# The tail of the mixture-of-experts phase: the last expert's down projection and its addition to the residual

A Trainium2 kernel in raw Bass, reviewed for correctness before it was run.

## The reference

~~~python
import numpy as np
import jax
import jax.numpy as jnp
def _softmax(x, axis=-1):
    return jax.nn.softmax(x, axis=axis)
def _gelu(x):
    return jax.nn.gelu(x, approximate=True)
def _silu(x):
    return jax.nn.silu(x)
def _sigmoid(x):
    return jax.nn.sigmoid(x)
def _layernorm(x, axis=-1, eps=1e-05):
    m = jnp.mean(x, axis=axis, keepdims=True)
    v = jnp.var(x, axis=axis, keepdims=True)
    return (x - m) / jnp.sqrt(v + eps)
def _scatter_add(tgt, idx, src, axis=0):
    return tgt.at[idx].add(src)
def _segment_sum(src, seg, n):
    return jax.ops.segment_sum(src, seg, n)
kernel_name = 'mk_perceiver_d1_seqx_r8_eabc8b'
def setup_inputs(seed: int=0):
    np.random.seed(seed)
    _w = jnp.asarray
    def _rec_inputs():
        import jax
        import jax.numpy as jnp
        _rk = jax.random.key(seed)
        x = -0.0003929 + 0.9999 * jax.random.normal(jax.random.fold_in(_rk, 1), (2, 128, 256), jnp.float32)
        _lenS = 128 - jax.random.randint(jax.random.fold_in(_rk, 7), (2,), 0, max(1, 128 // 4) + 1, jnp.int32)
        _lenS2 = 2048 - jax.random.randint(jax.random.fold_in(_rk, 8), (2,), 0, max(1, 2048 // 4) + 1, jnp.int32)
        _ctx_1024P = jax.random.normal(jax.random.fold_in(_rk, 11), (2, 16, 128), jnp.float32)
        _ctx_1024c = jax.random.dirichlet(jax.random.fold_in(_rk, 511), 0.3 * jnp.ones((16,), jnp.float32), (2, 2048))
        _ctx_1024t = jnp.einsum('bsk,bkd->bsd', _ctx_1024c, _ctx_1024P)
        _ctx_1024t = _ctx_1024t * jax.lax.rsqrt(jnp.mean(jnp.square(_ctx_1024t)) + 1e-12) * 0.953939
        ctx_1024 = -0.000494167 + 1.00018 * (_ctx_1024t + 0.3 * jax.random.normal(jax.random.fold_in(_rk, 611), (2, 2048, 128), jnp.float32))
        _validS = jnp.arange(128)[None, :] < _lenS[:, None]
        _validS2 = jnp.arange(2048)[None, :] < _lenS2[:, None]
        _causal = jnp.tril(jnp.ones((128, 128), dtype=bool))
        mask_BxS2_bf1 = jnp.ones((2, 2048), dtype=bool)
        return (x, ctx_1024, mask_BxS2_bf1)
    x, ctx_1024, mask_BxS2_bf1 = _rec_inputs()
    def _L0_xattn_setup():
        import jax, jax.numpy as jnp
        import numpy as np
        N_HEADS = 16
        N_KV_HEADS = 8
        HEAD_DIM = 128
        D_TEXT = 256
        D_VISION = 128
        GROUPS = N_HEADS // N_KV_HEADS
        key = jax.random.key(seed)
        ks = jax.random.split(key, 6)
        B, T_text, T_vis = (4, 256, 72)
        text_hidden = jax.random.normal(ks[0], (B, T_text, D_TEXT), dtype=jnp.float32)
        vision_tokens = jax.random.normal(ks[1], (B, T_vis, D_VISION), dtype=jnp.float32)
        vision_mask = jnp.ones((B, T_vis), dtype=bool)
        s = 0.02
        Wq = jax.random.normal(ks[2], (D_TEXT, N_HEADS * HEAD_DIM), dtype=jnp.float32) * s
        Wk = jax.random.normal(ks[3], (D_VISION, N_KV_HEADS * HEAD_DIM), dtype=jnp.float32) * s
        Wv = jax.random.normal(ks[4], (D_VISION, N_KV_HEADS * HEAD_DIM), dtype=jnp.float32) * s
        Wo = jax.random.normal(ks[5], (N_HEADS * HEAD_DIM, D_TEXT), dtype=jnp.float32) * s
        return {'text_hidden': text_hidden, 'vision_tokens': vision_tokens, 'vision_mask': vision_mask, 'Wq': Wq, 'Wk': Wk, 'Wv': Wv, 'Wo': Wo}
    _L0_xattn_all = _L0_xattn_setup()
    _L0_xattn_in = {k: v for k, v in _L0_xattn_all.items() if k in ('Wq', 'Wk', 'Wv', 'Wo')}
    del _L0_xattn_all
    def _L0_attn_setup():
        import jax, jax.numpy as jnp
        import numpy as np
        B, SQ, HIDDEN = (2, 256, 256)
        HEADS, GROUPS, KVC = (16, 4, 128)
        HPG = HEADS // GROUPS
        LAYER_INDEX = 1
        SCALE = KVC ** (-0.5)
        key = jax.random.key(seed)
        k1, k2, k3, k4 = jax.random.split(key, 4)
        return {'x': jax.random.normal(k1, (B, SQ, HIDDEN), jnp.float32), 'w_q': jax.random.normal(k2, (HIDDEN, HEADS * KVC), jnp.float32) * 0.02, 'w_kv': jax.random.normal(k3, (HIDDEN, 2 * GROUPS * KVC), jnp.float32) * 0.02, 'w_dense': jax.random.normal(k4, (HEADS * KVC, HIDDEN), jnp.float32) * 0.02}
    _L0_attn_all = _L0_attn_setup()
    _L0_attn_in = {k: v for k, v in _L0_attn_all.items() if k in ('w_q', 'w_kv', 'w_dense')}
    del _L0_attn_all
    def _L0_ffn_setup():
        import jax, jax.numpy as jnp
        import numpy as np
        B, S, H = (1, 128, 256)
        F = 128
        E = 16
        K = 2
        NS = 1
        ROUTE_SCALE = 1.0
        key = jax.random.key(seed)
        ks = jax.random.split(key, 8)
        def w(k, shape, fan_in):
            return jax.random.normal(k, shape, jnp.float32) * fan_in ** (-0.5)
        return {'hidden_states': jax.random.normal(ks[0], (B, S, H), jnp.float32), 'gate_w': w(ks[1], (H, E), H), 'expert_bias': jnp.zeros((E,), jnp.float32), 'shared_gate_w': w(ks[2], (H, F * NS), H), 'shared_up_w': w(ks[3], (H, F * NS), H), 'shared_down_w': w(ks[4], (F * NS, H), F * NS), 'experts_gate_up': w(ks[5], (E, H, 2 * F), H), 'experts_down': w(ks[6], (E, F, H), F)}
    _L0_ffn_all = _L0_ffn_setup()
    _L0_ffn_in = {k: v for k, v in _L0_ffn_all.items() if k in ('gate_w', 'expert_bias', 'shared_gate_w', 'shared_up_w', 'shared_down_w', 'experts_gate_up', 'experts_down')}
    del _L0_ffn_all
    return {'x': x, 'ctx_1024': ctx_1024, 'mask_BxS2_bf1': mask_BxS2_bf1, 'L0_xattn_Wq': _L0_xattn_in['Wq'], 'L0_xattn_Wk': _L0_xattn_in['Wk'], 'L0_xattn_Wv': _L0_xattn_in['Wv'], 'L0_xattn_Wo': _L0_xattn_in['Wo'], 'L0_attn_w_q': _L0_attn_in['w_q'], 'L0_attn_w_kv': _L0_attn_in['w_kv'], 'L0_attn_w_dense': _L0_attn_in['w_dense'], 'L0_ffn_gate_w': _L0_ffn_in['gate_w'], 'L0_ffn_expert_bias': _L0_ffn_in['expert_bias'], 'L0_ffn_shared_gate_w': _L0_ffn_in['shared_gate_w'], 'L0_ffn_shared_up_w': _L0_ffn_in['shared_up_w'], 'L0_ffn_shared_down_w': _L0_ffn_in['shared_down_w'], 'L0_ffn_experts_gate_up': _L0_ffn_in['experts_gate_up'], 'L0_ffn_experts_down': _L0_ffn_in['experts_down']}
def reference(x, ctx_1024, mask_BxS2_bf1, L0_xattn_Wq, L0_xattn_Wk, L0_xattn_Wv, L0_xattn_Wo, L0_attn_w_q, L0_attn_w_kv, L0_attn_w_dense, L0_ffn_gate_w, L0_ffn_expert_bias, L0_ffn_shared_gate_w, L0_ffn_shared_up_w, L0_ffn_shared_down_w, L0_ffn_experts_gate_up, L0_ffn_experts_down):
    import jax
    import jax.numpy as jnp
    def _L0_xattn_ref(text_hidden, vision_tokens, vision_mask, Wq, Wk, Wv, Wo):
        import jax, jax.numpy as jnp
        import numpy as np
        N_HEADS = 16
        N_KV_HEADS = 8
        HEAD_DIM = 128
        D_TEXT = 256
        D_VISION = 128
        GROUPS = N_HEADS // N_KV_HEADS
        B, T_text, _ = text_hidden.shape
        T_vis = vision_tokens.shape[1]
        scale = jnp.float32(np.sqrt(HEAD_DIM))
        q = (text_hidden @ Wq).reshape(B, T_text, N_HEADS, HEAD_DIM).transpose(0, 2, 1, 3)
        k = (vision_tokens @ Wk).reshape(B, T_vis, N_KV_HEADS, HEAD_DIM).transpose(0, 2, 1, 3)
        v = (vision_tokens @ Wv).reshape(B, T_vis, N_KV_HEADS, HEAD_DIM).transpose(0, 2, 1, 3)
        k = jnp.repeat(k, GROUPS, axis=1)
        v = jnp.repeat(v, GROUPS, axis=1)
        scores = jnp.einsum('bhtd,bhsd->bhts', q, k) / scale
        mask = vision_mask[:, None, None, :]
        scores = jnp.where(mask, scores, -jnp.inf)
        attn = jax.nn.softmax(scores, axis=-1)
        attn = jnp.nan_to_num(attn, nan=0.0)
        out = jnp.einsum('bhts,bhsd->bhtd', attn, v)
        out = out.transpose(0, 2, 1, 3).reshape(B, T_text, N_HEADS * HEAD_DIM)
        return out @ Wo
    def _L0_attn_ref(x, w_q, w_kv, w_dense):
        import jax, jax.numpy as jnp
        import numpy as np
        B, SQ, HIDDEN = (2, 256, 256)
        HEADS, GROUPS, KVC = (16, 4, 128)
        HPG = HEADS // GROUPS
        LAYER_INDEX = 1
        SCALE = KVC ** (-0.5)
        b, sq, _ = x.shape
        sk = sq
        q = jnp.einsum('bsh,he->bse', x, w_q).reshape(b, sq, GROUPS, HPG, KVC)
        kv = jnp.einsum('bsh,he->bse', x, w_kv)
        k, v = jnp.split(kv, 2, axis=-1)
        k = k.reshape(b, sk, GROUPS, KVC)
        v = v.reshape(b, sk, GROUPS, KVC)
        scores = jnp.einsum('bqgpd,bkgd->bgqpk', q, k) * (SCALE / LAYER_INDEX)
        scores = scores.astype(jnp.float32) * LAYER_INDEX
        causal = jnp.arange(sq)[:, None] >= jnp.arange(sk)[None, :]
        scores = jnp.where(causal[None, None, :, None, :], scores, -jnp.inf)
        probs = jax.nn.softmax(scores, axis=-1).astype(x.dtype)
        ctx = jnp.einsum('bgqpk,bkgd->bqgpd', probs, v).reshape(b, sq, HEADS * KVC)
        return jnp.einsum('bse,eh->bsh', ctx, w_dense)
    def _L0_ffn_ref(hidden_states, gate_w, expert_bias, shared_gate_w, shared_up_w, shared_down_w, experts_gate_up, experts_down):
        import jax, jax.numpy as jnp
        import numpy as np
        B, S, H = (1, 128, 256)
        F = 128
        E = 16
        K = 2
        NS = 1
        ROUTE_SCALE = 1.0
        b, s, h = hidden_states.shape
        x = hidden_states.reshape(-1, h)
        T = x.shape[0]
        router_logits = (x @ gate_w).astype(jnp.float32)
        scores = jax.nn.sigmoid(router_logits)
        _, selected = jax.lax.top_k(scores + expert_bias[None, :], K)
        top_scores = jnp.take_along_axis(scores, selected, axis=1)
        top_scores = top_scores / (top_scores.sum(-1, keepdims=True) + 1e-20)
        top_scores = top_scores * ROUTE_SCALE
        shared = jax.nn.silu(x @ shared_gate_w) * (x @ shared_up_w) @ shared_down_w
        comb = jnp.zeros((T, E), jnp.float32).at[jnp.arange(T)[:, None], selected].add(top_scores)
        routed = jnp.zeros_like(x)
        for e in range(E):
            gu = x @ experts_gate_up[e]
            g, u = jnp.split(gu, 2, axis=-1)
            routed = routed + comb[:, e:e + 1] * (jax.nn.silu(g) * u @ experts_down[e])
        return (shared + routed).reshape(b, s, h)
    x = x + _L0_xattn_ref(_layernorm(x, axis=-1), ctx_1024, mask_BxS2_bf1, L0_xattn_Wq, L0_xattn_Wk, L0_xattn_Wv, L0_xattn_Wo)
    x = x + _L0_attn_ref(_layernorm(x, axis=-1), L0_attn_w_q, L0_attn_w_kv, L0_attn_w_dense)
    x = x + _L0_ffn_ref(_layernorm(x, axis=-1), L0_ffn_gate_w, L0_ffn_expert_bias, L0_ffn_shared_gate_w, L0_ffn_shared_up_w, L0_ffn_shared_down_w, L0_ffn_experts_gate_up, L0_ffn_experts_down)
    return x
_drawn_inputs = setup_inputs
def setup_inputs(seed=0):
    import zlib
    import numpy as np
    out = dict(_drawn_inputs(seed))
    spreads = {'L0_ffn_expert_bias': (0.0, 0.1)}
    factors = {'L0_xattn_Wq': 3.14, 'L0_xattn_Wk': 3.142}
    for name, (base, spread) in spreads.items():
        noise = np.random.default_rng([zlib.crc32(name.encode()), seed]).standard_normal(out[name].shape)
        drawn = base * np.exp(spread * noise) if base else spread * noise
        out[name] = jnp.asarray(drawn.astype(out[name].dtype))
    for name, factor in factors.items():
        out[name] = (out[name] * factor).astype(out[name].dtype)
    return out
~~~

## The kernel before

This version passed the check below.

Parts that the change does not touch are left out, as marked.

~~~python
from contextlib import ExitStack
import concourse.bass as bass
from concourse import mybir
ALU = mybir.AluOpType
ACT = mybir.ActivationFunctionType
AX = mybir.AxisListType
F32 = mybir.dt.float32
F32R = mybir.dt.float32r
U8 = mybir.dt.uint8
P = 128
NEG = -1e38
EPS = 1e-5
def after(eng, sem, value):
    if not isinstance(value, int) or value > 0:
        eng.wait_ge(sem, value)
def perceiver_layer(nc, x, ctx_tokens, key_mask, xq_w, xk_w, xv_w, xo_w, sq_w, skv_w, sd_w,
                    gate_w, expert_bias, sh_gate_w, sh_up_w, sh_down_w, ex_gu_w, ex_down_w, out):
    B, T, H = x.shape
    _, KEYS, VIS = ctx_tokens.shape
    assert B == 2 and T == P and VIS == P and H == 2 * P
    HB = H // P
    XH = xq_w.shape[1] // P
    G = xk_w.shape[1] // P
    J = XH // G
    NBLK = KEYS // P
    CH = 512
    NCH = KEYS // CH
    SCALE = float(P) ** -0.5
    SH = sq_w.shape[1] // P
    R = skv_w.shape[1] // (2 * P)
    HR = SH // R
    E = gate_w.shape[1]
    F = ex_down_w.shape[1]
    RING = 4
    assert J == 2 and NCH == 4 and HR == 4 and F == P and E % RING == 0
    SPU = J * NCH
    STEPS = 2 * SPU
    LAG_T = SPU + 2
    LAG_A = LAG_T + 2
    NT = G * STEPS
    PTR = 4
# ... lines 42 to 52 left out
    with ExitStack() as stack:
        def sb(name, shape, dt=F32):
            return stack.enter_context(nc.sbuf_tensor(name, shape, dt))
        def sem(name):
            return stack.enter_context(nc.semaphore(name))
        resid = sb("resid", [P, B, H])
        xn = sb("xn", [P, B, H])
        xnT_hi = sb("xnT_hi", [P, HB, B * T], F32R)
# ... lines 61 to 99 left out
        ring_gu = sb("ring_gu", [P, RING, HB, 2 * F])
        ring_dn = sb("ring_dn", [P, RING, H])
        gatew = sb("gatew", [P, HB, E])
        gatew_hi = sb("gatew_hi", [P, HB, E], F32R)
# ... lines 104 to 109 left out
        wq2 = ctx_raw[:, 0:1024]
        wkv2 = ctx_raw[:, 1024:1536]
        wd2 = ctx_raw[:, 1536:2560]
        parts_hi = ctxT_hi[:].rearrange("p b k -> p (b k)")
        parts_lo = ctxT_lo[:].rearrange("p b k -> p (b k)")
        wq2_hi, wq2_lo = parts_hi[:, 0:1024], parts_lo[:, 0:1024]
        wk2_hi, wk2_lo = (v[:, 1024:1280].rearrange("p (k e) -> p k e", k=HB) for v in (parts_hi, parts_lo))
        wk2 = wkv2.rearrange("p (k s e) -> p k s e", k=HB, s=2)[:, :, 0, :]
        wv2_raw = wkv2.rearrange("p (k s e) -> p k s e", k=HB, s=2)[:, :, 1, :]
        wv2 = ctx_raw[:, 2560:2816].rearrange("p (k e) -> p k e", k=HB)
        wd2_hi, wd2_lo = parts_hi[:, 1536:2560], parts_lo[:, 1536:2560]
        c2_hi = parts_hi[:, 2560:3584].rearrange("p (b n) -> p b n", b=B)
        c2_lo = parts_lo[:, 2560:3584].rearrange("p (b n) -> p b n", b=B)
        gu_hi, gu_lo = (
            v[:].rearrange("p b i d -> p (b i d)")[:, 0:RING * HB * 2 * F].rearrange("p (s n) -> p s n", s=RING)
            for v in (ctx_hi, ctx_lo))
        dn_hi, dn_lo = (v[:].rearrange("p b i d -> p (b i d)")[:, RING * HB * 2 * F:][:, 0:RING * H]
                        .rearrange("p (s n) -> p s n", s=RING) for v in (ctx_hi, ctx_lo))
        hT_hi, hT_lo = pT_hi[:, :, 0:B * T], pT_lo[:, :, 0:B * T]
        work = probs[:].rearrange("p b j k -> p (b j k)")
        q2T = work[:, 0:1024].rearrange("p (h t) -> p h t", h=HR)
        k2T = work[:, 1024:1280]
        v2 = work[:, 1280:1536].rearrange("p (b d) -> p b d", b=B)
        p2 = work[:, 1536:2560].rearrange("p (b h k) -> p b h k", b=B, h=HR)
        p2T = work[:, 2560:3584].rearrange("p (b n) -> p b n", b=B)
        nm2 = work[:, 4608:4616].rearrange("p (b h) -> p b h", b=B)
        ds2 = work[:, 4624:4632].rearrange("p (b h) -> p b h", b=B)
        rd2 = work[:, 4640:4648].rearrange("p (b h) -> p b h", b=B)
        sg = work[:, 5120:5632].rearrange("p (s t) -> p s t", s=2)
        hT = work[:, 5632:6144].rearrange("p (s t) -> p s t", s=2)
        bank = [stack.enter_context(nc.psum_tensor(f"bank{i}", [P, CH], F32)) for i in range(8)]
        S_BANK, PT_BANK, O_BANK = bank[0:2], bank[2:4], bank[4:6]
        WQK_BANK, QYO_BANK = bank[6], bank[7]
        ld_x = sem("ld_x")
        ld_ctx = [sem(f"ld_ctx{i}") for i in range(B * NCH)]
        ld_mask = [sem(f"ld_mask{b}") for b in range(B)]
        ld_wq, ld_wk, ld_wv, ld_wo = sem("ld_wq"), sem("ld_wk"), sem("ld_wv"), sem("ld_wo")
        consts = sem("consts")
        mask_ready = sem("mask_ready")
        ln_stat, ln_pow, xn_ready = sem("ln_stat"), sem("ln_pow"), sem("xn_ready")
        xnT_psum, xnT_hi_ready, xnT_ready = sem("xnT_psum"), sem("xnT_hi_ready"), sem("xnT_ready")
        xnT_whole = sem("xnT_whole")
        wq_hi_ready, wq_ready = sem("wq_hi_ready"), sem("wq_ready")
        ctxT_psum, ctxT_hi_ready, ctxT_lo_ready = sem("ctxT_psum"), sem("ctxT_hi_ready"), sem("ctxT_lo_ready")
        ctx_hi_ready, ctx_lo_ready = sem("ctx_hi_ready"), sem("ctx_lo_ready")
        wv_hi_ready, wv_ready, wo_hi_ready, wo_ready = (
            sem("wv_hi_ready"), sem("wv_ready"), sem("wo_hi_ready"), sem("wo_ready"))
        wkT_psum, wkT_hi_ready, wkT_ready = sem("wkT_psum"), sem("wkT_hi_ready"), sem("wkT_ready")
        q_psum, q_hi_ready, q_ready = sem("q_psum"), sem("q_hi_ready"), sem("q_ready")
        qk_psum, qk_hi_ready, qk_lo_ready = sem("qk_psum"), sem("qk_hi_ready"), sem("qk_lo_ready")
        scores, masked, negmax_ready, exps = sem("scores"), sem("masked"), sem("negmax_ready"), sem("exps")
        pT_psum, pT_hi_ready, pT_lo_ready = sem("pT_psum"), sem("pT_hi_ready"), sem("pT_lo_ready")
        av = sem("av")
        rden_step = sem("rden_step")
        oT_hi_ready, oT_ready, y_psum, yT_hi_ready, yT_ready, out_psum, added = (
            sem("oT_hi_ready"), sem("oT_ready"), sem("y_psum"), sem("yT_hi_ready"), sem("yT_ready"),
            sem("out_psum"), sem("added"))
        ld_wq2, ld_wkv2, ld_wd2 = sem("ld_wq2"), sem("ld_wkv2"), sem("ld_wd2")
        wq2_hi_ready, wk2_hi_ready, wd2_hi_ready = sem("wq2_hi_ready"), sem("wk2_hi_ready"), sem("wd2_hi_ready")
        wq2_ready, wk2_ready, wd2_ready = sem("wq2_ready"), sem("wk2_ready"), sem("wd2_ready")
        wv2_ready = sem("wv2_ready")
        qa_psum, qb_psum, kv2_psum = sem("qa_psum"), sem("qb_psum"), sem("kv2_psum")
        first_q, first_kv, first_qk_ready, first_qb_ready = (
            sem("first_q"), sem("first_kv"), sem("first_qk_ready"), sem("first_qb_ready"))
# ... lines 174 to 180 left out
        ld_gu = [sem(f"ld_gu{i}") for i in range(RING)]
        ld_dn = [sem(f"ld_dn{i}") for i in range(RING)]
        gate_split, gu_hi_ready, gu_ready = sem("gate_split"), sem("gu_hi_ready"), sem("gu_ready")
        dn_hi_ready, dn_ready, h_hi_ready, h_lo_ready = (
            sem("dn_hi_ready"), sem("dn_ready"), sem("h_hi_ready"), sem("h_lo_ready"))
        logits, gate_exp, route_step = sem("logits"), sem("gate_exp"), sem("route_step")
        gu_psum, silu_ready, h_ready, down_psum, added3 = (
            sem("gu_psum"), sem("silu_ready"), sem("h_ready"), sem("down_psum"), sem("added3"))
        stored = sem("stored")
        block = stack.enter_context(nc.Block())
        @block.sync
        def _(sp):
            sp.dma_start(resid[:], x_v).then_inc(ld_x, 16)
            def load_q(g):
                after(sp, wq_ready, g)
# ... lines 196 to 216 left out
            load_q(1)
            with sp.Fori(1, G - 1) as g:
                load_q(g + 1)
                load_o(g)
# ... lines 221 to 238 left out
            sp.dma_start(ring_gu[:, 0, :, F:2 * F], sh_up_w.rearrange("(k p) f -> p k f", p=P)).then_inc(ld_gu[0], 16)
            sp.dma_start(ring_dn[:, 0, :], sh_down_w).then_inc(ld_dn[0], 16)
            for m in range(1, RING):
                sp.dma_start(ring_gu[:, m], exgu_v[m - 1]).then_inc(ld_gu[m], 16)
                sp.dma_start(ring_dn[:, m, :], ex_down_w[m - 1]).then_inc(ld_dn[m], 16)
            load_qkv(1)
            with sp.Fori(1, R - 1) as r:
                load_qkv(r + 1)
                load_d(r)
            load_d(R - 1)
            def load_expert(i, s):
# ... lines 250 to 252 left out
                sp.wait_ge(dn_ready, m - RING + 1)
                sp.dma_start(ring_dn[:, s, :], ex_down_w[m - 1]).then_inc(ld_dn[s], 16)
            with sp.Fori(1, E // RING) as i:
                for s in range(RING):
                    load_expert(i, s)
            load_expert(E // RING, 0)
            for b in range(B):
                sp.wait_ge(added3, B * E + b + 1)
                sp.dma_start(out_v[:, b, :], resid[:, b, :]).then_inc(stored, 16)
            sp.wait_ge(stored, 16 * B)
        @block.gpsimd
        def _(pool):
# ... lines 265 to 281 left out
            def split_wq(g):
# ... lines 283 to 285 left out
                pool.tensor_tensor(wq_hi[:].rearrange(flat), wq[:].rearrange(flat), ones[:],
                                   ALU.mult).then_inc(wq_hi_ready, 1)
                pool.wait_ge(wq_hi_ready, g + 1)
                rest(wq_lo[:].rearrange(flat), wq[:].rearrange(flat), wq_hi[:].rearrange(flat), wq_ready)
            def split_o(g):
                after(pool, out_psum, 2 * g)
                pool.wait_ge(ld_wv, 16 * (g + 1))
                pool.tensor_tensor(wv_hi[:], wv[:], ones[:, 0:P], ALU.mult).then_inc(wv_hi_ready, 1)
                pool.wait_ge(ld_wo, 16 * (g + 1))
                pool.tensor_tensor(wo_hi[:], wo[:], ones[:].rearrange("p (j n) -> p j n", j=J),
                                   ALU.mult).then_inc(wo_hi_ready, 1)
                pool.wait_ge(wv_hi_ready, g + 1)
                rest(wv_lo[:], wv[:], wv_hi[:], wv_ready)
# ... lines 299 to 304 left out
            def mask(b):
                pool.wait_ge(ld_mask[b], 16)
                for k in range(NCH):
                    pool.tensor_scalar(mask_bias[:, b, k * CH:(k + 1) * CH].rearrange("p (i q) -> p i q", q=P),
                                       mask8[:, b].rearrange("p (q i) -> p i q", i=NBLK)[:, 4 * k:4 * k + 4, :],
                                       -1.0, -NEG, ALU.add, ALU.mult).then_inc(mask_ready, 1)
            power(0, 0)
            power(1, 0)
# ... lines 313 to 331 left out
            def normalise(r):
                for b in range(B):
                    pool.wait_ge(s2_rden, 2 * r + b + 1)
                    pool.tensor_tensor(p2[:, b], p2[:, b], rd2[:, b].unsqueeze(2).broadcast_to([P, HR, P]),
                                       ALU.mult).then_inc(s2_probs, 1)
            split_q(0)
            split_k(0)
# ... lines 339 to 363 left out
            pool.wait_ge(dn_hi_ready, RING)
            pool.tensor_tensor(dn_lo, ring_dn[:], dn_hi.bitcast(F32), ALU.subtract).then_inc(dn_ready, RING)
            with pool.Fori(1, E // RING) as i:
                for s in range(RING):
# ... lines 368 to 370 left out
        def _(pe):
# ... lines 372 to 410 left out
            def step(g, n, scores_on, trans_on, av_on, fold_on, out_on):
                N = STEPS * g + n
                if scores_on:
# ... lines 414 to 421 left out
                    pe.matmul(S_BANK[n % 2][:], qk_hi[:, b, j], ctxT_hi[:, b, keys],
                              start=False, stop=True).then_inc(scores, 1)
                if trans_on:
                    t = N - LAG_T
# ... lines 426 to 501 left out
            for n in range(STEPS):
                step(G - 1, n, True, True, True, False, True)
            QA, QB, KV, D_BANK = bank[0], bank[1], bank[2], bank[7]
            SC, PC = bank[3:5], bank[5:7]
            XT = [(xnT_hi[:, k, :], xnT_lo[:, k, :]) for k in range(HB)]
# ... lines 507 to 577 left out
            for n in range(STEPS):
                step(G, n, False, n < LAG_T, n < LAG_A, False, True)
                if n == LAG_T:
                    xn_transpose(0, 1, WQK_BANK)
# ... lines 582 to 588 left out
                if n == 14:
                    keys_values2(0, of[0], first_kv)
                    keep_warm(bank[4], 3)
            pe.wait_ge(first_qk_ready, 2)
            pe.wait_ge(first_qb_ready, 1)
            scores2(0, 0)
            keep_warm(bank[4], 4)
            xn_transpose(1, 1, WQK_BANK)
            keep_warm(bank[4], 5)
            pe.wait_ge(xnT_ready, 2 * B)
            queries2(0, of[1])
            keys_values2(0, of[1], kv2_psum)
            group2(0, False, True)
            with pe.Fori(1, R - 1) as r:
                group2(r, True, True)
            group2(R - 1, True, False)
            keep_warm(QA, 2)
            attend2(R - 1)
# ... lines 607 to 609 left out
            GU, DWN = bank[0:2], bank[3:5]
            for b in range(B):
                xn_transpose(b, 2, (bank[2], bank[5])[b])
            keep_warm(QA, 5)
            pe.wait_ge(xnT_ready, 3 * B)
            def gate_up(i, s):
                m = RING * i + s
                pe.wait_ge(gu_ready, m + 1)
                after(pe, h_ready, m - 1)
                for half in range(2):
                    for k in range(HB):
# ... lines 621 to 623 left out
                mm.then_inc(gu_psum, 1)
            def down(i, s):
                m = RING * i + s
                pe.wait_ge(dn_ready, m + 1)
                pe.wait_ge(h_lo_ready, m + 1)
                after(pe, added3, B * (m - 1))
                for b in range(B):
                    rows = slice(b * T, (b + 1) * T)
                    mm = product(DWN[s % 2][:, b * H:(b + 1) * H], (hT_hi[:, s, rows], hT_lo[:, s, rows]),
                                 (dn_hi[:, s], dn_lo[:, s]), True, True)
                mm.then_inc(down_psum, 1)
            pe.wait_ge(gate_split, 2)
            for b in range(B):
                rows = slice(b * T, (b + 1) * T)
                for k in range(HB):
                    for n, (xv, wv_) in enumerate(((xnT_lo, gatew_lo), (xnT_lo, gatew_hi),
                                                   (xnT_hi, gatew_lo), (xnT_hi, gatew_hi))):
                        mm = pe.matmul(bank[6][:, b * E:(b + 1) * E], xv[:, k, rows], wv_[:, k, :],
                                       start=(k == 0 and n == 0), stop=(k == HB - 1 and n == 3))
            mm.then_inc(logits, 1)
            gate_up(0, 0)
            for s in range(1, RING):
                gate_up(0, s)
                if s >= 2:
                    down(0, s - 2)
            with pe.Fori(1, E // RING) as i:
                for s in range(RING):
                    gate_up(i, s)
                    if s < 2:
                        down(i - 1, s + 2)
                    else:
                        down(i, s - 2)
            gate_up(E // RING, 0)
            down(E // RING - 1, 2)
            down(E // RING - 1, 3)
            down(E // RING, 0)
        @block.scalar
        def _(act):
            act.preload_act_table(ACT.Exp)
            act.dma_start(ctx_raw[:, 0:CH], ctx_v[0, :, 0:CH]).then_inc(ld_ctx[0], 16)
            def ctx_chunk(c):
                b, k = divmod(c, NCH)
                act.wait_ge(ctxT_psum, c + 1)
                act.activation(ctxT_hi[:, b, k * CH:(k + 1) * CH], bank[2 + c % 4][:], ACT.Copy).then_inc(ctxT_hi_ready, 1)
            def ctx_round(c):
                b, k = divmod(c, NCH)
                act.wait_ge(ld_ctx[c], 16)
                act.activation(ctx_hi[:, b, 4 * k:4 * k + 4].rearrange("p i d -> p (i d)"),
                               ctx_raw[:, c * CH:(c + 1) * CH], ACT.Copy).then_inc(ctx_hi_ready, 1)
            def xnT_copy(b, n, src):
                act.wait_ge(xnT_psum, B * n + b + 1)
                rows = src[:, 0:HB * P].rearrange("p (k t) -> p k t", k=HB)
                act.activation(xnT_hi[:, :, b * T:(b + 1) * T], rows, ACT.Copy).then_inc(xnT_hi_ready, 1)
                return rows
            def xnT_copy_whole(b, rows):
                act.wait_ge(xnT_ready, B + b + 1)
                act.activation(xnT[:, :, b * T:(b + 1) * T], rows, ACT.Copy).then_inc(xnT_whole, 1)
            def wkT_copy(g):
                act.wait_ge(wkT_psum, g + 1)
                act.activation(wkT_hi[:], WQK_BANK[:, 0:P], ACT.Copy).then_inc(wkT_hi_ready, 1)
            def q_copy(g):
                act.wait_ge(q_psum, g + 1)
                act.activation(qT_hi[:], QYO_BANK[:], ACT.Copy).then_inc(q_hi_ready, 1)
            def fold_copy(g, b):
                if b == 0:
                    act.wait_ge(qk_psum, g + 1)
# ... lines 690 to 702 left out
            EXPS = {1: (-1, 1, 0), 3: (-1, 1, 1), 5: (0, 0, 0), 7: (0, 0, 1),
# ... lines 704 to 742 left out
            for n in range(STEPS):
                if n < NCH:
                    step(0, n, False, False, True, True, False)
                    ctx_chunk(NCH + n)
                    ctx_round(NCH + n)
                else:
                    step(0, n, n >= 5, n >= LAG_T, True, True, False)
            with act.Fori(1, G - 1) as g:
                for n in range(STEPS):
                    step(g, n, True, True, True, True, True)
            for n in range(STEPS):
                step(G - 1, n, True, True, False, True, True)
            QA, KV, PC = bank[0], bank[2], bank[5:7]
            def q_half(cols):
# ... lines 757 to 783 left out
            for n in range(STEPS):
                step(G, n, n < 5, n < LAG_T, False, False, True)
                if n == LAG_T:
                    xnT_copy_whole(0, xnT_copy(0, 1, WQK_BANK))
# ... lines 788 to 798 left out
            act.activation(k2T[:, T:2 * T], KV[:, T:2 * T], ACT.Copy).then_inc(k2_ready, 1)
            group2(0, False, True)
            with act.Fori(1, R - 1) as r:
                group2(r, True, True)
            group2(R - 1, True, False)
            for s in range(RING):
                act.wait_ge(ld_dn[s], 16)
                act.activation(dn_hi[:, s], ring_dn[:, s], ACT.Copy).then_inc(dn_hi_ready, 1)
            copy_c(R - 1)
            GU = bank[0:2]
            def silu(m, s):
                after(act, h_ready, m - 1)
                act.wait_ge(gu_psum, m + 1)
                act.activation(sg[:, s % 2], GU[s % 2][:, 0:B * T], ACT.Silu).then_inc(silu_ready, 1)
            for b in range(B):
                xnT_copy(b, 2, (bank[2], bank[5])[b])
            act.wait_ge(logits, 1)
            act.activation(sc.rearrange("p b e -> p (b e)"), bank[6][:, 0:B * E], ACT.Exp,
                           scale=-1.0).then_inc(gate_exp, 1)
            def round_gu(m, s, fill):
                act.wait_ge(gu_psum, m - RING + 1)
                act.wait_ge(ld_gu[s], fill)
                act.activation(gu_hi[:, s], ring_gu[:, s].rearrange("p k f -> p (k f)"),
                               ACT.Copy).then_inc(gu_hi_ready, 1)
            def round_dn(m, s, fill):
                act.wait_ge(down_psum, m - RING + 1)
                act.wait_ge(ld_dn[s], fill)
                act.activation(dn_hi[:, s], ring_dn[:, s], ACT.Copy).then_inc(dn_hi_ready, 1)
            def unit(i, s, gu_on, dn_on):
                m = RING * i + s
                silu(m, s)
                if gu_on:
                    t, turn = (s + 3) % RING, i + (s + 3) // RING
                    round_gu(m + 3, t, 16 * turn + (32 if t == 0 else 16))
                act.wait_ge(h_ready, m + 1)
                act.activation(hT_hi[:, s], hT[:, s % 2], ACT.Copy).then_inc(h_hi_ready, 1)
                if dn_on:
                    t, turn = (s + 1) % RING, i + (s + 1) // RING
                    round_dn(m + 1, t, 16 * (turn + 1))
            for s in range(RING):
                unit(0, s, s >= 1, s == RING - 1)
            with act.Fori(1, E // RING - 1) as i:
                for s in range(RING):
                    unit(i, s, True, True)
            for s in range(RING):
                unit(E // RING - 1, s, s < 2, True)
            unit(E // RING, 0, False, False)
        @block.vector
        def _(dve):
            def norm_stats(b, n):
                o = 3 * (B * n + b)
                dve.bn_stats(stats[:, b, :], resid[:, b, :]).then_inc(ln_stat, 1)
                dve.wait_ge(ln_stat, o + 1)
                dve.bn_aggr(meanvar[:, b, :], stats[:, b, :]).then_inc(ln_stat, 1)
                dve.wait_ge(ln_stat, o + 2)
                dve.tensor_scalar(var_eps[:, b], meanvar[:, b, 1:2], EPS, None, ALU.add).then_inc(ln_stat, 1)
            def norm_apply(b, n):
                dve.wait_ge(ln_pow, B * n + b + 1)
                after(dve, xnT_psum, B * (n - 1) + b + 1)
                dve.tensor_scalar(xn[:, b, :], resid[:, b, :], meanvar[:, b, 0:1], rstd[:, b],
                                  ALU.subtract, ALU.mult).then_inc(xn_ready, 1)
            def xnT_rest(b, n, src):
                dve.wait_ge(xnT_hi_ready, B * n + b + 1)
                dve.tensor_tensor(xnT_lo[:, :, b * T:(b + 1) * T], src[:, 0:HB * P].rearrange("p (k t) -> p k t", k=HB),
                                  xnT_hi[:, :, b * T:(b + 1) * T].bitcast(F32), ALU.subtract).then_inc(xnT_ready, 1)
            def ctx_chunk(c):
                b, k = divmod(c, NCH)
                dve.wait_ge(ctxT_hi_ready, c + 1)
                cols = slice(k * CH, (k + 1) * CH)
                dve.tensor_tensor(ctxT_lo[:, b, cols], bank[2 + c % 4][:], ctxT_hi[:, b, cols].bitcast(F32),
                                  ALU.subtract).then_inc(ctxT_lo_ready, 1)
            def fold_rest(g, b):
                dve.wait_ge(qk_hi_ready, 2 * g + b + 1)
                dve.tensor_tensor(qk_lo[:, b].rearrange("p j t -> p (j t)"), WQK_BANK[:, b * J * T:(b + 1) * J * T],
                                  qk_hi[:, b].bitcast(F32).rearrange("p j t -> p (j t)"),
                                  ALU.subtract).then_inc(qk_lo_ready, 1)
            def rest_of(lo, src, hi, hi_ready, count, ready):
# ... lines 876 to 881 left out
            def denominators(g, du):
                u, b = 2 * g + du, du % 2
                dve.wait_ge(exps, 4 * u + 4)
                dve.tensor_tensor(dsum[:, b], den[:, b, :, 0], den[:, b, :, 1], ALU.add).then_inc(rden_step, 1)
                dve.wait_ge(rden_step, 3 * u + 1)
                dve.reciprocal(dsum[:, b], dsum[:, b]).then_inc(rden_step, 1)
                dve.wait_ge(rden_step, 3 * u + 2)
                dve.scalar_tensor_tensor(rden[:, b], rmax[:, b, :, NCH - 1], NEG / 2, dsum[:, b],
                                         ALU.is_gt, ALU.mult).then_inc(rden_step, 1)
            EDGE = 9
            def step(g, n, scores_on, trans_on, fold_on, fold2_on, rden_on, out_on):
                N = STEPS * g + n
# ... lines 894 to 903 left out
                if scores_on:
                    keys = slice(k * CH, (k + 1) * CH)
                    dve.tensor_tensor_reduce(out=probs[:, b, j, keys], in0=S_BANK[n % 2][:], in1=mask_bias[:, b, keys],
                                             scale=1.0, scalar=(NEG if k == 0 else rmax[:, b, j, k - 1:k]),
                                             op0=ALU.add, op1=ALU.max,
                                             accum_out=rmax[:, b, j, k:k + 1]).then_inc(masked, 1)
                    if k == NCH - 1:
                        dve.wait_ge(masked, N + 1)
                        dve.tensor_scalar(negmax[:, b, j:j + 1], rmax[:, b, j, k:k + 1], -SCALE, None,
                                          ALU.mult).then_inc(negmax_ready, 1)
                if fold2_on and n == 1:
                    fold_rest(g, 1)
# ... lines 916 to 931 left out
                if out_on and n in (6, 14):
# ... lines 933 to 935 left out
                    for j in range(J):
                        if j:
                            dve.wait_ge(added, 2 * u + 1)
                        dve.scalar_tensor_tensor(resid[:, b, :], QYO_BANK[:, j * H:(j + 1) * H], rden[:, b, j:j + 1],
                                                 resid[:, b, :], ALU.mult, ALU.add).then_inc(added, 1)
            QB, KV, D_BANK = bank[1], bank[2], bank[7]
            SC, PC = bank[3:5], bank[5:7]
# ... lines 943 to 947 left out
            def scale2(r, b):
                dve.wait_ge(s2_psum, 2 * r + b + 1)
                dve.scalar_tensor_tensor(p2[:, b], SC[b][:].rearrange("p (h k) -> p h k", h=HR), SCALE,
                                         causal[:].unsqueeze(1).broadcast_to([P, HR, P]),
                                         ALU.mult, ALU.add).then_inc(s2_masked, 1)
            def max2(r, b):
                dve.wait_ge(s2_masked, 2 * r + b + 1)
# ... lines 955 to 986 left out
            for n in range(STEPS):
                if n % SPU < NCH:
                    dve.wait_ge(mask_ready, n // SPU * NCH + n % SPU + 1)
                step(0, n, True, n > LAG_T, True, True, n == 13, False)
                if n < NCH:
                    ctx_chunk(NCH + n)
            for n in range(EDGE):
                step(1, n, True, True, True, True, True, True)
            with dve.Fori(1, G - 1) as g:
                for n in range(EDGE, STEPS):
                    step(g, n, True, True, True, True, True, True)
                for n in range(EDGE):
                    step(g + 1, n, True, True, True, True, True, True)
            for n in range(EDGE, STEPS):
                step(G - 1, n, True, True, False, True, True, True)
            for n in range(STEPS):
                step(G, n, False, n <= LAG_T, False, False, n == 5, True)
                if n == 0:
                    dve.wait_ge(scores, NT)
# ... lines 1006 to 1038 left out
            def add2(r):
                dve.wait_ge(d2_psum, r + 1)
                rows = resid[:].rearrange("p b n -> p (b n)")
                dve.tensor_tensor(rows, D_BANK[:], rows, ALU.add).then_inc(added2, 1)
            def group2(r, before, behind, split):
                for b in range(0 if before else 1, B):
# ... lines 1045 to 1063 left out
            round_kv(1)
            group2(0, False, True, True)
            with dve.Fori(1, R - 2) as r:
                group2(r, True, True, True)
            group2(R - 2, True, True, False)
            group2(R - 1, True, False, False)
            rest_c(R - 1)
            GU, DWN = bank[0:2], bank[3:5]
# ... lines 1072 to 1087 left out
            for b in range(B):
                xnT_rest(b, 2, (bank[2], bank[5])[b])
            biased, eq, cand, hot1, hot2, comb = (route[:, i] for i in range(1, 7))
            top1, at1, top2, at2, total, rtotal = (r1[:, i] for i in range(6))
            def wide(v):
                return v.broadcast_to([P, B, E])
            flow = [0]
            def chained(ins):
                flow[0] += 1
                ins.then_inc(route_step, 1)
                dve.wait_ge(route_step, flow[0])
            def gated(m, s):
                dve.wait_ge(silu_ready, m + 1)
                dve.tensor_tensor(hT[:, s % 2], GU[s % 2][:, B * T:2 * B * T], sg[:, s % 2],
                                  ALU.mult).then_inc(h_ready, 1)
            def rest_h(m, s):
                dve.wait_ge(h_hi_ready, m + 1)
                dve.tensor_tensor(hT_lo[:, s], hT[:, s % 2], hT_hi[:, s].bitcast(F32),
                                  ALU.subtract).then_inc(h_lo_ready, 1)
            def router():
                dve.wait_ge(gate_exp, 1)
                chained(dve.tensor_scalar(sc, sc, 1.0, None, ALU.add))
                chained(dve.reciprocal(sc, sc))
                chained(dve.tensor_tensor(biased, sc, bias_b[:].broadcast_to([P, B, E]), ALU.add))
                for top, at, hot in ((top1, at1, hot1), (top2, at2, hot2)):
                    chained(dve.tensor_reduce(top, biased, AX.X, ALU.max))
                    chained(dve.tensor_tensor(eq, biased, wide(top), ALU.is_equal))
                    chained(dve.tensor_tensor(cand, eq, rank[:].broadcast_to([P, B, E]), ALU.mult))
                    chained(dve.tensor_reduce(at, cand, AX.X, ALU.max))
                    chained(dve.tensor_tensor(hot, cand, wide(at), ALU.is_equal))
                    if hot is hot2:
                        rest_h(0, 0)
                    gated(*((0, 0) if hot is hot1 else (1, 1)))
                    if hot is hot1:
                        chained(dve.scalar_tensor_tensor(biased, hot1, NEG, biased, ALU.mult, ALU.add))
                chained(dve.tensor_tensor(hot1, hot1, hot2, ALU.add))
                chained(dve.tensor_tensor(comb, hot1, sc, ALU.mult))
                chained(dve.tensor_reduce(total, comb, AX.X, ALU.add))
                chained(dve.tensor_scalar(total, total, 1e-20, None, ALU.add))
                chained(dve.reciprocal(rtotal, total))
                chained(dve.tensor_tensor(comb, comb, wide(rtotal), ALU.mult))
            def add_expert(m, s):
                dve.wait_ge(down_psum, m + 1)
                for b in range(B):
                    dve.wait_ge(added3, B * (m - 1) + b + 1)
                    dve.scalar_tensor_tensor(resid[:, b, :], DWN[s % 2][:, b * H:(b + 1) * H],
                                             comb[:, b, bass.ds(m - 1, 1)], resid[:, b, :],
                                             ALU.mult, ALU.add).then_inc(added3, 1)
            def unit(i, s, dn_on):
                m = RING * i + s
                gated(m, s)
                if isinstance(m, int) and m == RING - 1:
                    dve.wait_ge(down_psum, 1)
                    rows = resid[:].rearrange("p b n -> p (b n)")
                    dve.tensor_tensor(rows, DWN[0][:], rows, ALU.add).then_inc(added3, B)
                elif not isinstance(m, int) or m >= RING:
                    add_expert(m - 3, (s - 3) % RING)
                rest_h(m, s)
                if dn_on:
                    dve.wait_ge(dn_hi_ready, m + 2)
                    t = (s + 1) % RING
                    dve.tensor_tensor(dn_lo[:, t], ring_dn[:, t], dn_hi[:, t].bitcast(F32),
                                      ALU.subtract).then_inc(dn_ready, 1)
            router()
            rest_h(1, 1)
            dve.wait_ge(dn_ready, RING)
            for s in range(2, RING):
                unit(0, s, s == RING - 1)
            with dve.Fori(1, E // RING) as i:
                for s in range(RING):
                    unit(i, s, True)
            unit(E // RING, 0, False)
            for m in range(E - 2, E + 1):
                add_expert(m, m % RING)
_INS = ['x', 'ctx_1024', 'mask_BxS2_bf1', 'L0_xattn_Wq', 'L0_xattn_Wk', 'L0_xattn_Wv', 'L0_xattn_Wo',
        'L0_attn_w_q', 'L0_attn_w_kv', 'L0_attn_w_dense', 'L0_ffn_gate_w', 'L0_ffn_expert_bias',
        'L0_ffn_shared_gate_w', 'L0_ffn_shared_up_w', 'L0_ffn_shared_down_w', 'L0_ffn_experts_gate_up',
        'L0_ffn_experts_down']
_OUTS = [((2, 128, 256), 'float32')]
def kernel(**inputs):
    import numpy as _np
    import concourse.bacc as _bacc
    from concourse import mybir as _mybir
    from concourse.bass_utils import run_bass_kernel_spmd as _run
    nc = _bacc.Bacc("TRN2", target_bir_lowering=False, num_devices=1)
    arrays, args = {}, []
    for name in _INS:
        a = _np.ascontiguousarray(inputs[name])
        arrays[f"in_{name}_dram"] = a
        args.append(nc.dram_tensor(f"in_{name}_dram", a.shape, _mybir.dt.from_np(a.dtype), kind="ExternalInput").ap())
    for i, (shape, dtype) in enumerate(_OUTS):
        dt = _mybir.dt.from_np(_np.dtype(dtype))
        args.append(nc.dram_tensor(f"out_{i}_dram", shape, dt, kind="ExternalOutput").ap())
    perceiver_layer(nc, *args)
    r = _run(nc, [arrays], core_ids=[0])
    got = tuple(r.results[0][f"out_{i}_dram"] for i in range(len(_OUTS)))
    return got[0]
~~~

## The change

The last of the 17 feed-forward units (shared unit 0 plus experts 1 to 16) has no later work behind which its operand splitting can hide. The change drops the hi/lo split of its hidden activations and down weights, and multiplies the fp32 tiles `hT` and `ring_dn` directly, one matmul per batch row. Each batch row gets its own PSUM bank and its own count of `last_psum`, so VectorE can add row 0 while TensorE still computes row 1. The ScalarE and VectorE loops are peeled so that the split of unit 16 is never issued.

~~~diff
--- before.py
+++ after.py
@@ -136,11 +136,13 @@
         ds2 = work[:, 4624:4632].rearrange("p (b h) -> p b h", b=B)
         rd2 = work[:, 4640:4648].rearrange("p (b h) -> p b h", b=B)
         sg = work[:, 5120:5632].rearrange("p (s t) -> p s t", s=2)
         hT = work[:, 5632:6144].rearrange("p (s t) -> p s t", s=2)
+        last_psum = sem("last_psum")
         bank = [stack.enter_context(nc.psum_tensor(f"bank{i}", [P, CH], F32)) for i in range(8)]
         S_BANK, PT_BANK, O_BANK = bank[0:2], bank[2:4], bank[4:6]
         WQK_BANK, QYO_BANK = bank[6], bank[7]
+        LAST = bank[5:7]
         ld_x = sem("ld_x")
         ld_ctx = [sem(f"ld_ctx{i}") for i in range(B * NCH)]
         ld_mask = [sem(f"ld_mask{b}") for b in range(B)]
         ld_wq, ld_wk, ld_wv, ld_wo = sem("ld_wq"), sem("ld_wk"), sem("ld_wv"), sem("ld_wo")
@@ -655,9 +657,14 @@
                         down(i, s - 2)
             gate_up(E // RING, 0)
             down(E // RING - 1, 2)
             down(E // RING - 1, 3)
-            down(E // RING, 0)
+            pe.wait_ge(ld_dn[0], 16 * (E // RING + 1))
+            pe.wait_ge(h_ready, E + 1)
+            pe.wait_ge(added3, B * (E - 1))
+            for b in range(B):
+                pe.matmul(LAST[b][:, 0:H], hT[:, 0, b * T:(b + 1) * T], ring_dn[:, 0, :],
+                          start=True, stop=True).then_inc(last_psum, 1)
         @block.scalar
         def _(act):
             act.preload_act_table(ACT.Exp)
             act.dma_start(ctx_raw[:, 0:CH], ctx_v[0, :, 0:CH]).then_inc(ld_ctx[0], 16)
@@ -840,10 +847,10 @@
             with act.Fori(1, E // RING - 1) as i:
                 for s in range(RING):
                     unit(i, s, True, True)
             for s in range(RING):
-                unit(E // RING - 1, s, s < 2, True)
-            unit(E // RING, 0, False, False)
+                unit(E // RING - 1, s, s < 2, s < RING - 1)
+            silu(E, 0)
         @block.vector
         def _(dve):
             def norm_stats(b, n):
                 o = 3 * (B * n + b)
@@ -1152,14 +1159,20 @@
             rest_h(1, 1)
             dve.wait_ge(dn_ready, RING)
             for s in range(2, RING):
                 unit(0, s, s == RING - 1)
-            with dve.Fori(1, E // RING) as i:
+            with dve.Fori(1, E // RING - 1) as i:
                 for s in range(RING):
                     unit(i, s, True)
-            unit(E // RING, 0, False)
-            for m in range(E - 2, E + 1):
+            for s in range(RING):
+                unit(E // RING - 1, s, s < RING - 1)
+            gated(E, 0)
+            for m in range(E - 3, E):
                 add_expert(m, m % RING)
+            for b in range(B):
+                dve.wait_ge(last_psum, b + 1)
+                dve.scalar_tensor_tensor(resid[:, b, :], LAST[b][:, 0:H], comb[:, b, E - 1:E], resid[:, b, :],
+                                         ALU.mult, ALU.add).then_inc(added3, 1)
 _INS = ['x', 'ctx_1024', 'mask_BxS2_bf1', 'L0_xattn_Wq', 'L0_xattn_Wk', 'L0_xattn_Wv', 'L0_xattn_Wo',
         'L0_attn_w_q', 'L0_attn_w_kv', 'L0_attn_w_dense', 'L0_ffn_gate_w', 'L0_ffn_expert_bias',
         'L0_ffn_shared_gate_w', 'L0_ffn_shared_up_w', 'L0_ffn_shared_down_w', 'L0_ffn_experts_gate_up',
         'L0_ffn_experts_down']
~~~

## The check

The check is the build for the chip, then a run in the instruction-level simulator with its race detector on. The run must end, and the outputs must be finite and agree with the reference within bounds. The ways it can end:

A. it passes
B. a data race: two accesses to the same memory (SBUF, PSUM or DRAM) that nothing orders, a PSUM bank conflict among them
C. a semaphore race: a wait that different increments can meet, or an increment or clear that is not ordered with a wait and can change what the wait sees
D. deadlock or hang: instructions wait on each other for ever, whether the build finds the cycle, the simulator stops, or the run times out
E. NaN or inf turns up in an output or on the way
F. wrong values: finite, but they differ from the reference by more than the check allows
G. a read of memory that was never written or still holds another tile's data, or an access out of bounds
H. the build refuses the kernel: no space, an operand or instruction that the hardware rules do not allow, or a check of the builder such as low-precision accumulation
I. the chip stops the program with an error

## The review, before the run

Constants: B = 2, E = 16, RING = 4. Units are m = 0..16, and the last one uses slot 0.

**Residual chain on VectorE (least trusted).** Every `add_expert(m)` reads and rewrites `resid[:, b, :]`. It first runs `dve.wait_ge(added3, B * (m - 1) + b + 1)`, which is exactly the increment of the previous unit's write to the same row. For m = 16 those values would be 31 for b = 0 and 32 for b = 1.

The new tail replaces that call with `dve.wait_ge(last_psum, b + 1)` alone. The remaining question is whether `last_psum` carries the order indirectly.
- PE issues the last matmuls after `ld_dn[0]` ≥ 80, `h_ready` ≥ 17 and `added3` ≥ `B * (E - 1)` = 30.
- `added3` is 2 after the shared unit and 2(m+1) after expert m, so 30 is reached by expert 14.
- Expert 15 raises it to 31 and 32, which PE does not wait for.
- `h_ready` 17 comes from `gated(E, 0)`, issued before `add_expert(13)`.
- The waits inside `add_expert(15)` are for 29 and 30.

Nothing therefore orders expert 15's write of `resid[:, b, :]` before the final `scalar_tensor_tensor` that reads and rewrites the same bytes. Only VectorE queue order remains. The Trainium skill's VectorE page says that a same-engine read-after-write needs a semaphore and that the DRAIN does not make it safe.

The rest of the kernel agrees with that rule. `chained`, the `rden_step` and `ln_stat` waits, and `dve.wait_ge(added, 2 * u + 1)` all wait on the engine's own previous result. `add2` has no wait of its own, but its `d2_psum` presumably follows PE's wait before reusing `D_BANK`. The old tail got its order from the wait in `add_expert`; the new one has neither that wait nor a bank-reuse chain. Separate banks remove the very dependency that might have supplied it. The values probably come out right in an in-order simulation. A race detector should still report it.

**Checked and found safe**
- `ring_dn[:, 0]`: five loads (m = 0, 4, 8, 12, 16) make `ld_dn[0]` 80, equal to `16 * (E // RING + 1)`. Unit 16 no longer has split readers of this slot.
- `dn_ready`: four from GpSimd plus units 4..15 gives 16. `down` for m = 15 needs 16, and the visible load wait for m = 16 needs 13.
- `dn_hi_ready`: ScalarE and VectorE both stop at unit 15 (`s < RING - 1`), so the counts match.
- `h_hi_ready`, `h_lo_ready`, `down_psum`: each ends at 16, and no remaining wait exceeds 16.
- `hT[:, 0]`: `gated(E, 0)` writes it as the 17th `h_ready`; PE waits for 17 and nothing rewrites it. ScalarE's copy of unit 14 precedes `silu(E, 0)` in its program order.
- Peeling: loop i = 1, 2, then i = 3 in Python. The units add experts 1..12 and the tail adds 13, 14, 15 with slots 1, 2, 3. No expert is lost or doubled.
- `added3` final value: 2 + 30 + 2 = 34; the stores wait for 33 and 34.
- Bank 5: its transpose readers finish before `xnT_ready` ≥ 6. Bank 6: the logits read passes through `gate_exp`, the router and `added3` before PE writes again. Rows 0 and 1 use different banks, so reading one while writing the other cannot collide.
- Shapes and dtypes: fp32 [128,128] by [128,256] into 256 columns of one bank, with `start=True`. `comb[:, b, E - 1:E]` is expert 16's weight.
- Progress: `gate_up(16)`, `down(14)` and `down(15)` precede the last PE waits, and their inputs do not depend on the tail. No cycle.
- Numerics: full fp32 replaces the split product, so accuracy should not fall.

Chances: A 17%, B 74%, C 3%, D 2%, E 0.5%, F 1.5%, G 0.5%, H 1%, I 0.5%.

Forecast: B.

## The result

The version failed with a data race.

~~~text
RaceCondition: Single-core race (core 0)
READ(resid) without proper synchronization with prior op WRITE(resid) which is DVE instruction #761, but this READ is only synchronized with DVE instructions through #760.
Prior Instruction I-3788 : DVE TensorScalarPtr wait:S[added3]>=29 out=[dt.float32@resid_set:[[512, 128], [1, 256]]] in=[dt.float32@bank4_set:[[512, 128], [1, 256]], dt.float32@route_set+206:[[320, 128], [1, 1]], dt.float32@resid_set:[[512, 128], [1, 256]]] op0=AluOpType.mult reverse0=False op1=AluOpType.add reverse1=False apply_transpose=False is_tensor_scalar_addr=False is_scalar_tensor_tensor=True is_tensor_tensor_scan=False negate_second_output=False  update:S[added3]++1
Current Instruction I-3792 : DVE TensorScalarPtr wait:S[last_psum]>=1 out=[dt.float32@resid_set:[[512, 128], [1, 256]]] in=[dt.float32@bank5_set:[[512, 128], [1, 256]], dt.float32@route_set+207:[[320, 128], [1, 1]], dt.float32@resid_set:[[512, 128], [1, 256]]] op0=AluOpType.mult reverse0=False op1=AluOpType.add reverse1=False apply_transpose=False is_tensor_scalar_addr=False is_scalar_tensor_tensor=True is_tensor_tensor_scan=False negate_second_output=False  update:S[added3]++1
~~~

## The repair

A later version passed the same check. Against the failing version:

~~~diff
--- before.py
+++ after.py
@@ -654,19 +654,18 @@
                     if s < 2:
                         down(i - 1, s + 2)
                     else:
                         down(i, s - 2)
             gate_up(E // RING, 0)
             down(E // RING - 1, 2)
             down(E // RING - 1, 3)
             pe.wait_ge(ld_dn[0], 16 * (E // RING + 1))
             pe.wait_ge(h_ready, E + 1)
-            pe.wait_ge(added3, B * (E - 1))
             for b in range(B):
                 pe.matmul(LAST[b][:, 0:H], hT[:, 0, b * T:(b + 1) * T], ring_dn[:, 0, :],
                           start=True, stop=True).then_inc(last_psum, 1)
         @block.scalar
         def _(act):
             act.preload_act_table(ACT.Exp)
             act.dma_start(ctx_raw[:, 0:CH], ctx_v[0, :, 0:CH]).then_inc(ld_ctx[0], 16)
             def ctx_chunk(c):
                 b, k = divmod(c, NCH)
@@ -1164,18 +1163,19 @@
                 for s in range(RING):
                     unit(i, s, True)
             for s in range(RING):
                 unit(E // RING - 1, s, s < RING - 1)
             gated(E, 0)
             for m in range(E - 3, E):
                 add_expert(m, m % RING)
             for b in range(B):
                 dve.wait_ge(last_psum, b + 1)
+                dve.wait_ge(added3, B * (E - 1) + b + 1)
                 dve.scalar_tensor_tensor(resid[:, b, :], LAST[b][:, 0:H], comb[:, b, E - 1:E], resid[:, b, :],
                                          ALU.mult, ALU.add).then_inc(added3, 1)
 _INS = ['x', 'ctx_1024', 'mask_BxS2_bf1', 'L0_xattn_Wq', 'L0_xattn_Wk', 'L0_xattn_Wv', 'L0_xattn_Wo',
         'L0_attn_w_q', 'L0_attn_w_kv', 'L0_attn_w_dense', 'L0_ffn_gate_w', 'L0_ffn_expert_bias',
         'L0_ffn_shared_gate_w', 'L0_ffn_shared_up_w', 'L0_ffn_shared_down_w', 'L0_ffn_experts_gate_up',
         'L0_ffn_experts_down']
 _OUTS = [((2, 128, 256), 'float32')]
 def kernel(**inputs):
     import numpy as _np
~~~

## Which parts matter

Each of these was run through the same check:

- only the part of the repair at lines 663 to 663 (from `pe.wait_ge(added3, B * (E - 1))`) of the failing version: failed with a data race, as before
- only the part of the repair at lines 1173 to 1173 (from `dve.scalar_tensor_tensor(resid[:, b, :], LAST[b][:, 0:H], comb[:, b, E`) of the failing version: passed the check

## Why

**The fault.** The last two VectorE instructions read and rewrite `resid[:, b, :]` after `dve.wait_ge(last_psum, b + 1)` alone. No wait covers the previous write to the same row, which `add_expert(15)` makes on the same engine.

**Counting `added3`.** The shared unit adds B = 2. Each `add_expert(m)` adds one per row, so the count is 2m + 2 after expert m: 30 after expert 14 and 32 after expert 15. Inside `add_expert(m)` the wait is `B * (m - 1) + b + 1`, which is exactly the increment of the previous unit's write to that row. For m = 15 the values are 29 and 30. Before the change unit 16 also went through `add_expert`, with waits for 31 and 32. The new tail left those two waits out.

**The message.** The prior instruction waits for `S[added3]>=29`, and reads `bank4_set` and `route_set+206`. That is `add_expert(15)` for row 0: `DWN[3 % 2]` is `bank[4]`, and the wait value is 2 · 14 + 1. The current instruction waits for `S[last_psum]>=1`, and reads `bank5_set` and `route_set+207`. That is the new add for row 0, one expert column further on. Both touch `resid_set` at the same offset.

**Why `last_psum` does not order them.** TensorE reaches the last matmuls after `ld_dn[0]` ≥ 80, `h_ready` ≥ 17 and `added3` ≥ 30. The 30 is met by expert 14's second row, and the 17th `h_ready` comes from `gated(E, 0)`, which is issued before `add_expert(13)`. TensorE can therefore signal `last_psum` without expert 15 having written anything. VectorE's own latest wait on `added3`, in expert 15's second row, is also for 30. This fits the tool's "only synchronized with DVE instructions through #760": the covered instructions end just before expert 15's first write, #761.

Row 1 has the same gap, since its add waits for `last_psum` ≥ 2 and nothing waits for 32. The tool stopped at row 0, so the row 1 race was not reported.

**The repair.** The effective line is `dve.wait_ge(added3, B * (E - 1) + b + 1)`, which waits for 31 and 32. VectorE makes these increments in queue order, so 31 is expert 15's write of row 0 and 32 its write of row 1. The wait orders both the read and the rewrite, restores the values that `add_expert(16)` used, and so supplies the missing order itself. The run with this line alone passed.

Removing `pe.wait_ge(added3, B * (E - 1))` has nothing to do with the race: with that removal alone the check failed with a data race as before. The removal is nevertheless acceptable, since the full repair passed. The matmuls write `LAST`, banks 5 and 6, which the adds covered by that count of 30 do not read. What remains, `h_ready` ≥ 17, already places TensorE after the router, which waited for `gate_exp`, the last read of bank 6.

**Not settled.** No run shows whether the failing version's numbers would have been right, or what either edit does to the running time.

## On a chip

Harm on a chip is not shown for this exact pair. The Trainium skill's VectorE page measured stale same-engine read-after-write on trn2 between consecutive instructions with no semaphore, but says that one intervening VectorE instruction removed it in the cases measured, and here one such instruction lies between the two accesses of each row. The order thus rests on spacing and not on any wait; if it failed, expert 15's contribution could be lost from part of `resid`.

## The review in hindsight

The review was right in both letter and cause. The deciding step was to set the values of the old `add_expert(16)`, 31 and 32, against what the new wait really carries. It did so by following `last_psum` back to TensorE's `added3` ≥ 30 and seeing that expert 15 lies beyond it.

One remark is wrong: "Separate banks remove the very dependency that might have supplied it." In the old tail `down` ran `after(pe, added3, B * (m - 1))`, which for m = 16 is also 30, because bank 3 was last read by expert 14. Reusing that bank would have ordered nothing against expert 15. The order came only from the wait inside `add_expert`. The slip does not change the forecast.

## What to carry to other kernels

When a helper call is replaced by inline code, list every wait inside the helper and find each one, or an order at least as late, in the replacement. For an accumulator that VectorE reads and rewrites, each update needs a wait or an explicit drain that orders it after VectorE's own previous update; queue order on VectorE does not count. A semaphore from another engine stands in for a wait on that update only if its increment comes after a wait for the last update or for a later compute instruction of VectorE, made by that engine or by one it waited on, so compare the number waited for (30 here) with the number needed (31 and 32).
